# A change to a kernel

A Trainium2 kernel in raw Bass. Each change is traced through the code before it is run; then its result is given, and at the end why.

## The inputs

From the reference program:

~~~python
kernel_name = 'mk_flamingo_gated_d2_seqx_r8_9b69f9'
~~~

The reference program's inputs, by name, type and shape:

~~~text
x: float32 [32, 64, 128]
ctx_1024: float32 [32, 64, 128]
g_xattn: float32 [2]
g_ffn: float32 [2]
L0_xattn_Wq: float32 [128, 128]
L0_xattn_bq: float32 [128]
L0_xattn_Wk: float32 [128, 128]
L0_xattn_bk: float32 [128]
L0_xattn_Wv: float32 [128, 128]
L0_xattn_bv: float32 [128]
L0_xattn_Wo: float32 [128, 128]
L0_xattn_bo: float32 [128]
L0_ffn_Wr: float32 [128, 8]
L0_ffn_W1: float32 [8, 128, 512]
L0_ffn_b1: float32 [8, 512]
L0_ffn_W2: float32 [8, 512, 128]
L0_ffn_b2: float32 [8, 128]
L1_xattn_Wq: float32 [128, 128]
L1_xattn_bq: float32 [128]
L1_xattn_Wk: float32 [128, 128]
L1_xattn_bk: float32 [128]
L1_xattn_Wv: float32 [128, 128]
L1_xattn_bv: float32 [128]
L1_xattn_Wo: float32 [128, 128]
L1_xattn_bo: float32 [128]
L1_ffn_w_gate: float32 [352, 128]
L1_ffn_w_up: float32 [352, 128]
L1_ffn_w_down: float32 [128, 352]
~~~

## The kernel

This version passes the check below. Parts that the changes do not touch are left out, as marked.

~~~python
from contextlib import ExitStack
import numpy as np
import concourse.bass as bass
from concourse import mybir
F32 = mybir.dt.float32
I32 = mybir.dt.int32
ALU = mybir.AluOpType
ACT = mybir.ActivationFunctionType
AX = mybir.AxisListType.X
P = 128
B, S, D = 32, 64, 128
TILES = B * S // P
H, HD = 16, 8
E, FF, TOPK = 8, 512, 2
FC = FF // P
MLP = 352
MT = 3
BLK = 16
FINE = 2.0 ** 22
EPS = 1e-5
G4 = TILES // 4
PAIRS = TILES // 2
RPT = 2
MOE_TILES = (B * TOPK + E * (RPT - 1)) // RPT
SLOTS = RPT * MOE_TILES
NCOL = max(B, MOE_TILES)
NONE = B
WEXP = FF + FC * D + FC
DFT = 32
SPARE = RPT
ROWS = B + SPARE
RADIX = 64
FAR = 3.0e38
RPC = 4
CODES = SLOTS // RPC
CODE_MAX = RADIX ** RPC - 1
CTX_BANK = (4, 6, 7, 4)
TOP4 = 4
_COLS = [
# ... lines 40 to 46 left out
COL = {}
# ... lines 48 to 51 left out
NPAR = _n
NPAR_K, NPAR_A = COL["cos"][0], COL["wo0"][0]
class Steps:
    def __init__(self, eng, sem):
        self.eng, self.sem, self.base, self.n = eng, sem, 0, 0
    def at(self, base):
        self.base, self.n = base, 0
    def did(self, ins):
        ins.then_inc(self.sem, 1)
        self.n += 1
        return ins
    def mark(self, ins):
        self.did(ins)
        return self.base + self.n
    def after(self, count):
        self.eng.wait_ge(self.sem, count)
    def settle(self):
        self.eng.wait_ge(self.sem, self.base + self.n)
    def step(self, ins):
        self.did(ins)
        self.settle()
def build(nc, a):
    with ExitStack() as ctx:
        def sb(name, cols, dt=F32):
            return ctx.enter_context(nc.sbuf_tensor("s_" + name, [P] + list(cols), dt))
# ... lines 77 to 85 left out
        ps = ctx.enter_context(nc.psum_tensor("ps", [P, 8, 512], F32))
        def shaped(v, shape):
            if len(shape) == 1:
                return v
            names = "abcdef"[:len(shape)]
            return v.rearrange(f"p ({' '.join(names)}) -> p {' '.join(names)}", **dict(zip(names, shape)))
        def carve(start, *shape):
            return shaped(region[:, start:start + int(np.prod(shape))], shape)
        taken = [0]
        def sm(*shape):
            lo = taken[0]
            taken[0] += int(np.prod(shape))
            return shaped(small[:, lo:taken[0]], shape)
        def pc(name, parts=P):
            lo, hi = COL[name]
            return par[0:parts, lo:hi]
        def tile(v, t):
            return v[:, t, :] if isinstance(t, int) else v[:, bass.ds(t, 1), :].rearrange("p a d -> p (a d)")
# ... lines 104 to 124 left out
        NW = 2 * MT * P + MLP
        NB_W = NW // BLK
        wnat, wv, wm, wd_ = (carve(19712 + NW * i, NW) for i in range(4))
        wguT, wdT = carve(24320, 2 * MT * P), carve(25088, MT, D)
        xf, qf = carve(10240, TILES * P), carve(12288, B, 2, DFT)
        pp, pq = carve(14336, B, 2, DFT), carve(16384, B, 2, DFT)
# ... lines 131 to 140 left out
        hm, hd = ([carve(k + 2 * MLP * i, 2 * MLP) for i in range(2)] for k in range(12 * MLP, 20 * MLP, 4 * MLP))
        hT = [carve(7040 + 2 * MT * P * i, 2, MT, P) for i in range(2)]
        stats, mv, ve, rstd = sm(TILES, 6), sm(TILES, 2), sm(TILES), sm(TILES)
        negmean, shift, spare = sm(TILES), sm(TILES), sm(1)
# ... lines 145 to 157 left out
        NH = MLP // BLK
        hsc, hin = ([sm(2 * NH) for _ in range(3)] for _ in range(2))
        hmx = [sm(2 * NH, 2)[:, :, 0] for _ in range(3)]
        assert taken[0] <= 2136, taken[0]
        names = """ld_wk ld_par ld_x0 ld_x1 ld_ctx0 ld_ctx1 ld_ctx2 q_raw q_turned ld_rest ld_ctxn ld_wall ld_ffn kbd_first kbd_second kbd_done spare_zero vbd_zero vbd_half hmask_ready bias_rows bias_product bias_ready x_biased gates preloaded
# ... lines 163 to 170 left out
        y1_done y1_ready o_done x3_done
        xn_d xv_done xm_done xd_done xq_done xqt_done xqt_used gate_done gu_done sg_done hh_done hv_done hm_done hd_done hq_done ht_done ht_used dn_done x4_done out_done dve_d""".split()
        m = {n: ctx.enter_context(nc.semaphore(n)) for n in names}
        x_sem = [m["ld_x0"], m["ld_x1"]]
# ... lines 175 to 195 left out
        def powers(pool, g0, g1):
            ln["pool"] += 1
            pool.wait_ge(m["ve_ready"], 2 * ln["pool"])
            pool.tensor_tensor(rstd[:, g0:g1], ve[:, g0:g1], pc("half")[:, g0:g1], ALU.pow).then_inc(m["pow_done"], 1)
            pool.wait_ge(m["pow_done"], ln["pool"])
            pool.tensor_tensor(shift[:, g0:g1], negmean[:, g0:g1], rstd[:, g0:g1], ALU.mult).then_inc(m["rstd_ready"], 1)
        def blocks(z):
            return z.rearrange("p (n k) -> p n k", k=BLK)
        def spread(z, nblk):
            return z.unsqueeze(2).broadcast_to([P, nblk, BLK])
        def fp4_scale(eng, st, src, nblk, amax, sc, inv, v):
            st.step(eng.tensor_reduce(amax, blocks(src), AX, ALU.max, apply_absolute_value=True))
            st.step(eng.tensor_scalar(sc, amax, FINE / 6.0, FINE * 1e-12, ALU.mult, ALU.max))
            st.step(eng.reciprocal(inv, sc))
            return fp4_shrunk(eng, blocks(v), blocks(src), spread(inv, nblk))
        def fp4_shrunk(eng, out, src, inv):
            return eng.scalar_tensor_tensor(out, src, 1.0 - 2.0 ** -24, inv, ALU.mult, ALU.mult)
        def fp4_off(eng, out, mag, z):
            return eng.scalar_tensor_tensor(out, mag, 1.5, z, ALU.max, ALU.subtract)
        def fp4_round(eng, st, v, mag, diff):
            st.step(fp4_off(eng, diff, mag, v))
            return fp4_off(eng, diff, mag, diff)
        def fp4_unscale(eng, diff, sc, nblk, out):
            return eng.tensor_tensor(blocks(out), blocks(diff), spread(sc, nblk), ALU.mult)
        @block.sync
        def _(sp):
            xs = a["x"].rearrange("(t u) s d -> (u s) t d", u=2)
            sp.dma_start(par[:, 0:NPAR_K], a["par"][:, 0:NPAR_K]).then_inc(m["ld_wk"], 16)
            sp.dma_start(ctxS[:, 0:8 * S], a["ctxT"][:, 0:8 * S]).then_inc(m["ld_ctx0"], 16)
            sp.dma_start(par[:, NPAR_K:NPAR_A], a["par"][:, NPAR_K:NPAR_A]).then_inc(m["ld_par"], 16)
            sp.dma_start(ctxS[:, 8 * S:16 * S], a["ctxT"][:, 8 * S:16 * S]).then_inc(m["ld_ctx1"], 16)
            sp.dma_start(x[:, 0:TILES // 2, :], xs[:, 0:TILES // 2, :]).then_inc(m["ld_x0"], 16)
            sp.dma_start(ctxS[:, 16 * S:B * S], a["ctxT"][:, 16 * S:B * S]).then_inc(m["ld_ctx2"], 16)
            sp.dma_start(x[:, TILES // 2:TILES, :], xs[:, TILES // 2:TILES, :]).then_inc(m["ld_x1"], 16)
            sp.dma_start(par[:, NPAR_A:NPAR], a["par"][:, NPAR_A:NPAR]).then_inc(m["ld_rest"], 16)
            sp.dma_start(ctxN[:], a["ctx"].rearrange("(t u) s d -> (u s) t d", u=2)).then_inc(m["ld_ctxn"], 16)
            for e in range(E):
                sp.dma_start(wall[:, e, :], a["wall"][e]).then_inc(m["ld_wall"], 16)
            sp.wait_ge(m["x1_done"], TILES)
            sp.dma_start(wnat, a["ffn"]).then_inc(m["ld_ffn"], 16)
            sp.wait_ge(m["ld_wall"], 16 * E)
            sp.wait_ge(m["experts_ready"], 1)
            def feed(j):
                e = sp.value_load(experts[0:1, j:j + 1], min_val=0, max_val=E - 1)
                if j >= 6:
                    sp.wait_ge(m["y2_done"], j - 5)
                sp.dma_start(wbuf[j % 6], wall[:, bass.ds(e, 1), :].rearrange("p a w -> p (a w)")).then_inc(w_sem[j % 6], 16)
            for j in range(MOE_TILES):
                feed(j)
            out = a["out"].rearrange("(q t u) s d -> q (u s) t d", t=2, u=2)
            for q in range(PAIRS):
                sp.wait_ge(m["x4_done"], q + 1)
                sp.dma_start(out[q], x[:, 2 * q:2 * q + 2, :]).then_inc(m["out_done"], 16)
            sp.wait_ge(m["out_done"], 16 * PAIRS)
        @block.gpsimd
        def _(pool):
# ... lines 252 to 258 left out
            def bias_rows():
                pool.wait_ge(m["ld_rest"], 16)
                pool.tensor_copy(bvrep, pc("bv_col")[:, H:H + 1].broadcast_to([P, P])).then_inc(m["bias_rows"], 1)
                pool.tensor_copy(borow, pc("ident")[:, H:H + 1].broadcast_to([P, P])).then_inc(m["bias_rows"], 1)
            def head_blocks(g):
                pool.wait_ge(m["rope_sum"], g + 1)
                pool.wait_ge(m["s_done"], 4 * (g - 1))
                cols = kT[:, 8 * g:8 * g + 8, :].rearrange("p b s -> p (b s)")
                for j in range(8):
                    pool.tensor_scalar(kbd[g % 2][:, j, :], cols, hmask[:, j:j + 1], None, ALU.mult).then_inc(m["kbd_done"], 1)
# ... lines 269 to 277 left out
            def bias_added(g):
                pool.wait_ge(m["xn_a_late" if g >= 2 else "xn_a"], 4 * (g % 2) + 4)
                pool.wait_ge(m["bias_ready"], 1)
                pool.tensor_tensor(x[:, 4 * g:4 * g + 4, :], x[:, 4 * g:4 * g + 4, :],
                                   bout.unsqueeze(1).broadcast_to([P, 4, D]), ALU.add).then_inc(m["x_biased"], 1)
            def late_queries(g):
                for j, table in enumerate(("cos", "sin")):
                    pool.wait_ge(m["q_raw"], 2 * (g - 2) + j + 1)
                    pool.tensor_tensor(qraw[g - 2][j], qraw[g - 2][j], pc(table).unsqueeze(1).broadcast_to([P, 8, S]),
                                       ALU.mult).then_inc(m["q_turned"], 1)
                pool.wait_ge(m["q_turned"], 2 * (g - 1))
                pool.tensor_tensor(qT[:, 8 * g:8 * g + 8, :], qraw[g - 2][0], qraw[g - 2][1], ALU.add).then_inc(m["rope_sum"], 1)
# ... lines 290 to 302 left out
            pool.wait_ge(m["packed_ready"], 1)
            def gather(first, last):
                for i in range(first, last):
                    code = pool.value_load(packed[0:1, i:i + 1], min_val=0, max_val=CODE_MAX)
                    rows = [((code // RADIX ** k) % RADIX).with_bounds(min_val=0, max_val=ROWS - 1) for k in range(RPC)]
# ... lines 308 to 314 left out
            pool.wait_ge(m["wsc_ready"], 1)
            pool.tensor_tensor(blocks(wv), blocks(wnat), spread(win, NB_W), ALU.mult).then_inc(m["wv_ready"], 1)
            gather(6, 7)
            pool.wait_ge(m["wabs_ready"], 1)
            pool.tensor_tensor(blocks(wm), blocks(wm), spread(win, NB_W), ALU.mult).then_inc(m["wm_ready"], 1)
            gather(7, 8)
            pool.wait_ge(m["wm_ready"], 1)
            pool.tensor_scalar(wm, wm, FINE, 1.5, ALU.mult, ALU.max).then_inc(m["wm_ready"], 1)
            gather(8, 10)
            pool.wait_ge(m["wv_ready"], 1)
# ... lines 325 to 336 left out
            def values_added(q):
                pool.wait_ge(m["of_done"], 2 * q + 2)
                pool.tensor_tensor(of1[:, 2 * q:2 * q + 2, :], of1[:, 2 * q:2 * q + 2, :], of2[:, 2 * q:2 * q + 2, :],
                                   ALU.add).then_inc(m["of_ready"], 1)
            def x_unscale(g):
                pool.wait_ge(m["xd_done"], g + 1)
                fp4_unscale(pool, qd[g % 2], xsc[g % 2], 4 * D // BLK, qv[g % 2]).then_inc(m["xq_done"], 1)
            for q in range(PAIRS):
                values_added(q)
            powers(pool, 0, 4)
# ... lines 347 to 350 left out
            x_unscale(1)
            for q in range(1, PAIRS + 1):
                u = (q - 1) % 2
                pool.wait_ge(m["hd_done"], q)
                if q >= 3:
                    pool.wait_ge(m["ht_done"], q - 2)
                fp4_unscale(pool, hd[u], hsc[(q - 1) % 3], 2 * NH, hq[u].rearrange("p a n -> p (a n)")).then_inc(m["hq_done"], 1)
                if q in (2, 4):
                    x_unscale(q // 2 + 1)
        @block.scalar
        def _(act):
            def preload(function):
                act.activation(spare, pc("gate")[:, 0:1], function).then_inc(m["preloaded"], 1)
                preloads.append(function)
                act.wait_ge(m["preloaded"], len(preloads))
# ... lines 366 to 368 left out
            def values_kept(r):
                act.wait_ge(m["v_done"], r + 1)
                for half in range(2):
                    rows = slice(S * half, S * half + S)
                    src = ps[rows, 4 + r % 2, :].rearrange("p (b c h d) -> p b c h d", b=4, c=8, h=2)[:, :, :, half, :]
                    lo = (HD + 1) * half
                    act.copy(vbd[rows, 4 * r:4 * r + 4, :, lo:lo + HD], src).then_inc(m["v_used"], 1)
            def x_transposed(g):
                act.wait_ge(m["tr1"], g + 1)
                act.copy(xt[:, 512 * g:512 * g + 512], ps[:, 6 + g % 2, :]).then_inc(m["tr1_used"], 1)
            act.wait_ge(m["vbd_zero"], 2)
            act.wait_ge(m["vbd_half"], 2)
# ... lines 381 to 384 left out
            x_transposed(1)
            def key_blocks(g, first, last):
                act.wait_ge(m["hmask_ready"], 2)
                act.wait_ge(m["rope_sum"], g + 1)
                cols = kT[:, 8 * g:8 * g + 8, :].rearrange("p b s -> p (b s)")
                for j in range(first, last):
                    act.activation(kbd[g][:, j, :], cols, ACT.Identity, scale=hmask[:, j:j + 1]).then_inc(m["kbd_second" if g else "kbd_first"], 1)
            def late_projection(g):
                act.wait_ge(m["proj"], G4 + g + 1)
                col = COL["bias0"][0]
                for j in range(2):
                    act.activation(qraw[g - 2][j].rearrange("p b s -> p (b s)"), ps[:, 2 * g + j, :], ACT.Identity,
                                   bias=par[:, col + j:col + j + 1]).then_inc(m["q_raw"], 1)
# ... lines 398 to 405 left out
            def exponent(t):
                act.wait_ge(m["s_sub"], t + 1)
                act.activation(pr[t % 2], ssub[t % 2].rearrange("p h s -> p (h s)"), ACT.Exp, scale=scale).then_inc(m["exp_done"], 1)
            def probs_turned(t):
                for half in range(2):
                    act.wait_ge(m["tp_done"], 2 * t + (half + 1))
                    act.copy(pT[t % 2][:, 4 * half:4 * half + 4, :].rearrange("p a c -> p (a c)"),
                             ps[:, 4 + half, :]).then_inc(m["pt_done"], 1)
            def output_turned(t):
                act.wait_ge(m["at_done"], t + 1)
                act.copy(anT[t % 2], ps[:, 6 + t % 2, 2 * P:3 * P]).then_inc(m["at_copied"], 1)
            def context_turned(g):
                act.wait_ge(m["cf_done"], g + 1)
                act.copy(ctxF[:, 512 * g:512 * g + 512], ps[:, CTX_BANK[g], :]).then_inc(m["cf_used"], 1)
            def tokens_turned(g):
                act.wait_ge(m["tr2"], g + 1)
                act.copy(xt[:, 512 * g:512 * g + 512], ps[:, g, :]).then_inc(m["tr2_used"], 1)
            def kv_turned(n):
                act.wait_ge(m["kv_done"], n + 1)
                z, bank = (kf, 6 + n % 2) if n < G4 else (vf, 2 + n % 2)
                act.copy(z[:, 8 * (n % G4):8 * (n % G4) + 8].rearrange("p b c s -> p (b c s)"), ps[:, bank, :]).then_inc(m["kv_used"], 1)
            late_projection(2)
            exponent(0)
# ... lines 429 to 456 left out
            def gelu(j):
                act.wait_ge(m["h_done"], j + 1)
                for c in range(FC):
                    ins = act.activation(hg[j % 3][:, c, :], ps[:, j % 3, RPT * S * c:RPT * S * (c + 1)], ACT.Gelu,
                                         bias=wbuf[j % 6][:, FF + FC * D + c:FF + FC * D + c + 1])
                ins.then_inc(m["hg_done"], 1)
# ... lines 463 to 468 left out
            def weights_turned(g):
                act.wait_ge(m["wq_tr"], g + 1)
                dst = wdT.rearrange("p c d -> p (c d)") if g == 2 else wguT[:, MT * P * g:MT * P * (g + 1)]
                src = ps[:, 2 + g % 2, 0:MT * P]
                ins = act.activation(dst, src, ACT.Identity, scale=tg[:, 3:4]) if g == 2 else act.copy(dst, src)
                ins.then_inc(m["wq_used"], 1)
            def x_turned(g):
                act.wait_ge(m["xf_done"], g + 1)
                act.copy(xf[:, 512 * g:512 * g + 512], ps[:, 2 * (g % 2), :]).then_inc(m["xf_used"], 1)
            def sums_read(k):
                act.wait_ge(m["hs_done"], k + 1)
                if k:
                    act.wait_ge(m["hs_turned"], k)
                act.copy(cfs.rearrange("p k c -> p (k c)"), ps[:, 4 + k, :]).then_inc(m["hs_read"], 1)
            def sums_turned(k):
                act.wait_ge(m["hs_turned"], k + 1)
                if k:
                    act.wait_ge(m["corr_done"], k)
                act.copy(cfT.rearrange("p n c -> p (n c)"), ps[:, 6, 0:2 * P]).then_inc(m["cf_ready"], 1)
            def exp_lead(k):
                act.wait_ge(m["lead_ready"], k + 1)
                act.activation(ec, lead, ACT.Exp).then_inc(m["lead_exp"], 1)
            def turn_gx(k):
                act.wait_ge(m["lags_turned"], k + 1)
                if k:
                    act.wait_ge(m["g_done"], 4 * k)
                act.copy(gx, ps[:, 4 + 2 * k, 0:P].rearrange("p (t h) -> p t h", h=H).unsqueeze(3).broadcast_to([P, TILES // 2, H, HD])
                         ).then_inc(m["gx_ready"], 1)
            def y1_turned(g):
                act.wait_ge(m["y1_done"], g + 1)
                act.copy(y1.rearrange("p a b -> p (a b)"), ps[:, 4, :]).then_inc(m["y1_ready"], 1)
            kv_turned(2)
            kv_turned(3)
# ... lines 502 to 506 left out
            sums_turned(0)
            kv_turned(4)
            exp_lead(0)
            sums_read(1)
            sums_turned(1)
            turn_gx(0)
            kv_turned(5)
            exp_lead(1)
            kv_turned(6)
            turn_gx(1)
            kv_turned(7)
            preload(ACT.Silu)
            weights_turned(0)
            weights_turned(1)
            y1_turned(0)
            weights_turned(2)
            y1_turned(1)
            def turned_x(g):
                act.wait_ge(m["xqt_done"], g + 1)
                if g >= 2:
                    act.wait_ge(m["gu_done"], 2 * (g - 1))
                act.copy(xqT[g % 2], ps[:, 0, :]).then_inc(m["xqt_used"], 1)
            def silu(q):
                act.wait_ge(m["gate_done"], q + 1)
                act.activation(sg[q % 2], ps[:, 1:3, 0:MLP], ACT.Silu).then_inc(m["sg_done"], 1)
            def magnitude(q):
                act.wait_ge(m["hv_done"], q + 1)
                if q >= 2:
                    act.wait_ge(m["hd_done"], q - 1)
                act.activation(hm[q % 2], hh[q % 2].rearrange("p a n -> p (a n)"), ACT.Abs, scale=FINE).then_inc(m["hm_done"], 1)
            def x_magnitude(g):
                act.wait_ge(m["xv_done"], g + 1)
                if g >= 2:
                    act.wait_ge(m["xd_done"], g - 1)
                act.activation(qm[g % 2], qv[g % 2], ACT.Abs, scale=FINE).then_inc(m["xm_done"], 1)
            normalise(act, 0, 4, m["xn_d"], 11)
            y1_turned(2)
            normalise(act, 4, 8, m["xn_d"], 12)
            x_magnitude(0)
            y1_turned(3)
            turned_x(0)
            normalise(act, 8, 12, m["xn_d"], 13)
            silu(0)
            x_magnitude(1)
            normalise(act, 12, 16, m["xn_d"], 14)
            def finish(q):
                act.wait_ge(m["dn_done"], q + 1)
                act.copy(x[:, 2 * q:2 * q + 2, :].rearrange("p t d -> p (t d)"), ps[:, 7, 0:2 * D]).then_inc(m["x4_done"], 1)
            for q in range(PAIRS + 2):
                if q + 1 < PAIRS:
                    silu(q + 1)
                if q < PAIRS:
                    magnitude(q)
                if q in (1, 3):
                    x_magnitude((q + 3) // 2)
                if q >= 2:
                    finish(q - 2)
                if 1 <= q <= PAIRS:
                    act.wait_ge(m["ht_done"], q)
                    act.copy(hT[(q - 1) % 2].rearrange("p a k b -> p a (k b)"), ps[:, 5:7, 0:MT * P]).then_inc(m["ht_used"], 1)
                if q in (0, 2, 4):
                    turned_x(q // 2 + 1)
        @block.vector
        def _(dve):
            st = Steps(dve, m["dve_a"])
            dve.memset(vbd[0:S, :, :, HD + 1:2 * HD + 2], 0.0).then_inc(m["vbd_zero"], 1)
            dve.memset(vbd[0:S, :, :, HD:HD + 1], 1.0).then_inc(m["vbd_zero"], 1)
            dve.wait_ge(m["ld_par"], 16)
            dve.tensor_reduce(hsum, pc("ident").rearrange("p (h d) -> p h d", d=HD), AX, ALU.add).then_inc(m["hmask_ready"], 1)
            dve.wait_ge(m["hmask_ready"], 1)
            dve.tensor_tensor(hmask, hsum[:, 0:8], hsum[:, 8:H], ALU.add).then_inc(m["hmask_ready"], 1)
            for r in range(G4 + 2):
                if r in (1, 2):
                    dve.wait_ge(x_sem[r - 1], 16)
                    ln_stats(dve, st, 8 * (r - 1), 8 * r)
                col = COL["bias0"][0] + (2 if r < G4 else 0)
                dve.wait_ge(m["proj"], r + 1)
                if r >= 2:
                    dve.wait_ge(m["rope_sum"], r - 1)
                for j, table in enumerate(("cos", "sin")):
                    dve.scalar_tensor_tensor(
                        rt[r % 2][j], ps[:, 2 * (r % 2) + j, :].rearrange("p (b s) -> p b s", s=S), par[:, col + j:col + j + 1],
                        pc(table).unsqueeze(1).broadcast_to([P, 8, S]), ALU.add, ALU.mult).then_inc(m["rope_half"], 1)
                if r == 2:
                    dve.wait_ge(m["rope_sum"], 1)
                    dve.wait_ge(m["hmask_ready"], 2)
                    for j in range(4):
                        dve.tensor_scalar(kbd[0][:, j, :], kT[:, 0:8, :].rearrange("p b s -> p (b s)"), hmask[:, j:j + 1], None,
                                          ALU.mult).then_inc(m["kbd_first"], 1)
                if r == 3:
                    normalise(dve, TILES // 2, TILES, m["xn_a_late"], 2)
            def scores(u):
                return ps[:, 2 * u:2 * u + 2, :].rearrange("p a (h k) -> p (a h) k", k=S)
            def values_out(u):
                return ps[:, 6 + u, 0:H * (HD + 1)].rearrange("p (h d) -> p h d", d=HD + 1)
            def row_max(t):
                dve.wait_ge(m["s_done"], t + 1)
                dve.tensor_reduce(mx[t % 2], scores(t % 2), AX, ALU.max).then_inc(m["mx_done"], 1)
            def subtract(t):
                dve.wait_ge(m["mx_done"], t + 1)
                if t >= 2:
                    dve.wait_ge(m["exp_done"], t - 1)
                else:
                    dve.wait_ge(m["rope_sum"], G4 + 1 + t)
                dve.tensor_tensor(ssub[t % 2], scores(t % 2), mx[t % 2].unsqueeze(2).broadcast_to([P, H, S]),
                                  ALU.subtract).then_inc(m["s_sub"], 1)
            def inverse_sums(t):
                dve.wait_ge(m["pv_done"], t + 1)
                dve.reciprocal(rl[t % 2], values_out(t % 2)[:, :, HD]).then_inc(m["rl_done"], 1)
            def divide(t):
                dve.wait_ge(m["rl_done"], t + 1)
                dve.tensor_tensor(an[t % 2].rearrange("p (h d) -> p h d", d=HD), values_out(t % 2)[:, :, 0:HD],
                                  rl[t % 2].unsqueeze(2).broadcast_to([P, H, HD]), ALU.mult).then_inc(m["an_done"], 1)
            def add_out(t):
                dve.wait_ge(m["y_done"], t + 1)
                dve.wait_ge(m["x_biased"], t // 4 + 1)
                dve.scalar_tensor_tensor(x[:, t, :], ps[:, 6 + t % 2, 3 * P:4 * P], tg[:, 0:1], x[:, t, :],
                                         ALU.mult, ALU.add).then_inc(m["x1_done"], 1)
# ... lines 625 to 651 left out
            def pool_group(g):
                dve.wait_ge(m["tr2_used"], g + 1)
                dve.tensor_reduce(pooled[:, 8 * g:8 * g + 8], xt[:, 512 * g:512 * g + 512].rearrange("p (b s) -> p b s", s=S),
                                  AX, ALU.add).then_inc(m["pooled_ready"], 1)
            pool_group(0)
            normalise(dve, TILES - 1, TILES, m["xn_b_late"], 6)
# ... lines 658 to 660 left out
            dve.wait_ge(m["route_mm"], 1)
            sr.step(dve.tensor_scalar(lg[0:B], ps[0:B, 1, 0:E], 1.0 / S, None, ALU.mult))
            sr.step(dve.max(lmax[0:B], lg[0:B]))
            sr.step(dve.max_index(lidx[0:B], lmax[0:B], lg[0:B]))
            sr.step(dve.tensor_copy(lidf[0:B], lidx[0:B, 0:2]))
            for k in range(2):
                sr.did(dve.tensor_scalar(oh[0:B, k, :], pc("iota_e", B), lidf[0:B, k:k + 1], None, ALU.is_equal))
# ... lines 668 to 671 left out
            sr.did(dve.tensor_copy(rank[0:B], ps[0:B, 2, 0:E]))
            sr.step(dve.tensor_scalar(tcol[0:E], ps[0:E, 1, 0:NCOL], 1.0 / RPT, (RPT - 1) / (2.0 * RPT), ALU.mult, ALU.add))
            dve.tensor_scalar(tcol[0:E], tcol[0:E], 1.5 * 2 ** 23, 1.5 * 2 ** 23, ALU.add, ALU.subtract).then_inc(m["route_in"], 1)
            dve.wait_ge(m["le_ready"], 1)
            sr.step(dve.tensor_scalar(ls[0:B], le[0:B], 1.0, None, ALU.add))
            sr.step(dve.reciprocal(lw[0:B, 0:1], ls[0:B]))
            dve.wait_ge(m["route_mm"], 3)
            dve.tensor_tensor(tend[0:E], ps[0:E, 2, P:P + MOE_TILES], pc("iota_j", E), ALU.is_le).then_inc(m["route_in"], 1)
            sr.step(dve.scalar_tensor_tensor(base2[0:B], ps[0:B, 0, 0:E], float(RPT), rank[0:B], ALU.mult, ALU.add))
            for k in range(2):
                sr.did(dve.tensor_tensor(slot_t[0:B, k, :], oh[0:B, k, :], base2[0:B], ALU.mult))
            sr.settle()
            sr.step(dve.tensor_reduce(slot_k[0:B], slot_t[0:B], AX, ALU.add))
            dve.wait_ge(m["route_mm"], 4)
            dve.tensor_scalar(experts[0:1], ps[0:1, 3, 0:MOE_TILES], float(E - 1), None, ALU.min).then_inc(m["experts_ready"], 1)
# ... lines 687 to 689 left out
            dve.tensor_tensor(ohb[0:B], ohs[0:B, 0, :], ohs[0:B, 1, :], ALU.add).then_inc(m["route_in"], 1)
            sr.step(dve.tensor_tensor(lw[0:B, 1:2], le[0:B], lw[0:B, 0:1], ALU.mult))
            dve.wait_ge(m["route_mm"], 5)
            sr.step(dve.scalar_tensor_tensor(pk[0:1], ps[0:1, 0, 0:SLOTS], 0.0, pc("spare", 1), ALU.is_equal, ALU.mult))
            sr.step(dve.scalar_tensor_tensor(pk[0:1], ps[0:1, 0, 0:SLOTS], float(NONE), pk[0:1], ALU.add, ALU.add))
            slot = pk[0:1].rearrange("p (j k) -> p j k", k=RPC)
            high = slot[:, :, RPC - 1]
            for k in reversed(range(RPC - 1)):
                sr.step(dve.scalar_tensor_tensor(pk1[0:1], high, float(RADIX), slot[:, :, k], ALU.mult, ALU.add))
                high = pk1[0:1]
            dve.tensor_copy(packed[0:1], pk1[0:1]).then_inc(m["packed_ready"], 1)
            sr.did(dve.tensor_scalar(wt[0:B], oh[0:B, 0, :], lw[0:B, 0:1], None, ALU.mult))
            sr.step(dve.tensor_scalar(ohw[0:B], ohs[0:B, 0, :], lw[0:B, 0:1], None, ALU.mult))
            dve.scalar_tensor_tensor(wt[0:B], oh[0:B, 1, :], lw[0:B, 1:2], wt[0:B], ALU.mult, ALU.add).then_inc(m["wt_ready"], 1)
            dve.scalar_tensor_tensor(ohw[0:B], ohs[0:B, 1, :], lw[0:B, 1:2], ohw[0:B], ALU.mult, ALU.add).then_inc(m["wt_ready"], 1)
# ... lines 705 to 714 left out
            def rows_of(i):
                code = dve.value_load(packed[0:1, i:i + 1], min_val=0, max_val=CODE_MAX)
                return [((code // RADIX ** k) % RADIX).with_bounds(min_val=0, max_val=ROWS - 1) for k in range(RPC)]
# ... lines 718 to 726 left out
            for i in range(CODES):
# ... lines 728 to 731 left out
                if i == 1:
                    dve.wait_ge(m["ld_ffn"], 16)
                    sr.did(dve.tensor_reduce(wmx, blocks(wnat), AX, ALU.max, apply_absolute_value=True))
                if i == 2:
                    sr.settle()
                    sr.step(dve.tensor_scalar(wsc, wmx, FINE / 6.0, FINE * 1e-12, ALU.mult, ALU.max))
                    sr.did(dve.reciprocal(win, wsc))
                if i == 3:
# ... lines 740 to 743 left out
            def group(z, g):
                return z[:, 4 * g:4 * g + 4, :].rearrange("p t d -> p (t d)")
            def moe_out(g):
                dve.wait_ge(m["x2_tr"], g + 1)
                dve.scalar_tensor_tensor(group(x, g), ps[:, 4 + g % 2, :], tg[:, 1:2], group(x, g),
                                         ALU.mult, ALU.add).then_inc(m["x2_done"], 1)
                dve.wait_ge(m["x2_done"], g + 1)
                ln_stats(dve, dc, 4 * g, 4 * g + 4)
            def products(g):
                rows = slice(8 * g, 8 * g + 8)
                dve.wait_ge(m["q_done"], g + 1)
                dve.wait_ge(m["kv_used"], g + 1)
                qps = ps[:, 2 * (g % 2) + 1, :].rearrange("p (b c s) -> p b c s", c=2, s=DFT)
                for z, k in ((pp, kf[:, rows]), (pq, kf[:, rows, ::-1, :])):
                    dve.tensor_tensor(z[:, rows], qps, k, ALU.mult).then_inc(m["pp_done"], 1)
            def best_lags(k):
# ... lines 760 to 762 left out
                for b in range(2):
                    dc.did(dve.max(v8[:, b, :], corr[:, b, :]))
                dc.settle()
                dve.tensor_tensor(lead, corr, v8[:, :, 0:1].broadcast_to([P, 2, S]), ALU.subtract).then_inc(m["lead_ready"], 1)
                dc.step(dve.memset(v8[:, :, TOP4:8], FAR))
                for b in range(2):
                    dc.did(dve.match_replace(rest[:, b, :], v8[:, b, :], corr[:, b, :], -FAR))
                dc.settle()
                dve.wait_ge(m["lead_exp"], k + 1)
                dc.step(dve.scalar_tensor_tensor(sel, rest, -0.5 * FAR, ec, ALU.is_le, ALU.mult))
                dc.step(dve.tensor_reduce(s4, sel, AX, ALU.add))
                dc.step(dve.reciprocal(s4, s4))
                if k:
                    dve.wait_ge(m["lags_turned"], k)
                dve.tensor_tensor(gw, sel, s4.unsqueeze(2).broadcast_to([P, 2, S]), ALU.mult).then_inc(m["lags_ready"], 1)
            def roll_values(q):
                dve.wait_ge(m["kv_used"], G4 + q // 2 + 1)
                dve.wait_ge(m["g_done"], q + 1)
                rows = slice(4 * q, 4 * q + 4)
                for z, (o, v) in enumerate(((of1, vf[:, rows]), (of2, vf[:, rows, ::-1, :]))):
                    gps = ps[:, q % 2, :].rearrange("p (t z u c s) -> p z t u c s", t=2, z=2, u=2, c=2)[:, z]
                    dve.tensor_tensor(o[:, 2 * q:2 * q + 2, :], gps, v, ALU.mult).then_inc(m["of_done"], 1)
            def bias_added(g):
                dve.wait_ge(m["bo_scaled"], 1)
                dve.wait_ge(*((m["xn_c_late"], 4) if g == 3 else (m["xn_c"], 4 * g + 4)))
                dve.tensor_tensor(x[:, 4 * g:4 * g + 4, :], x[:, 4 * g:4 * g + 4, :],
                                  bo1g.unsqueeze(1).broadcast_to([P, 4, D]), ALU.add).then_inc(m["bo_added"], 1)
            for g in range(G4):
                moe_out(g)
            dve.tensor_scalar(bo1g, pc("bo1"), tg[:, 2:3], None, ALU.mult).then_inc(m["bo_scaled"], 1)
            products(0)
            bias_added(0)
            products(1)
            bias_added(1)
            products(2)
            bias_added(2)
            bias_added(3)
            products(3)
            best_lags(0)
            best_lags(1)
            for q in range(PAIRS):
                roll_values(q)
            dd = Steps(dve, m["dve_d"])
            def attention_out(g):
                dve.wait_ge(m["bo_added"], g + 1)
                dve.wait_ge(m["o_done"], g + 1)
                dve.scalar_tensor_tensor(group(x, g), ps[:, 5, :], tg[:, 2:3], group(x, g), ALU.mult, ALU.add).then_inc(m["x3_done"], 1)
            def x_stats(g):
                dve.wait_ge(m["x3_done"], g + 1)
                ln_stats(dve, dd, 4 * g, 4 * g + 4)
            def x_scale(g):
                u = g % 2
                dve.wait_ge(m["xn_d"], 4 * g + 4)
                if g >= 2:
                    dve.wait_ge(m["xqt_done"], g - 1)
                fp4_scale(dve, dd, xn[:, 4 * g:4 * g + 4, :].rearrange("p t d -> p (t d)"), 4 * D // BLK,
                          xmx[u], xsc[u], xin[u], qv[u]).then_inc(m["xv_done"], 1)
            def x_round(g):
                dve.wait_ge(m["xm_done"], g + 1)
                fp4_round(dve, dd, qv[g % 2], qm[g % 2], qd[g % 2]).then_inc(m["xd_done"], 1)
            def pair_step(q):
                u, w, n3 = q % 2, (q - 1) % 2, q % 3
                first, second = q < PAIRS, 1 <= q <= PAIRS
                if first:
                    dve.wait_ge(m["sg_done"], q + 1)
                    dve.wait_ge(m["gu_done"], q + 1)
                    dve.tensor_tensor(hh[u], sg[u], ps[:, 3:5, 0:MLP], ALU.mult).then_inc(m["hh_done"], 1)
                if first:
                    if q >= 3:
                        dve.wait_ge(m["hq_done"], q - 2)
                    dve.wait_ge(m["hh_done"], q + 1)
                    flat = hh[u].rearrange("p a n -> p (a n)")
                    dd.step(dve.tensor_reduce(hmx[n3], blocks(flat), AX, ALU.max, apply_absolute_value=True))
                    dd.step(dve.tensor_scalar(hsc[n3], hmx[n3], FINE / 6.0, FINE * 1e-12, ALU.mult, ALU.max))
                    dd.step(dve.reciprocal(hin[n3], hsc[n3]))
                if second:
                    dve.wait_ge(m["hm_done"], q)
                    dd.step(fp4_off(dve, hd[w], hm[w], hh[w].rearrange("p a n -> p (a n)")))
                    fp4_off(dve, hd[w], hm[w], hd[w]).then_inc(m["hd_done"], 1)
                if first:
                    fp4_shrunk(dve, blocks(flat), blocks(flat), spread(hin[n3], 2 * NH)).then_inc(m["hv_done"], 1)
            def out_and_stats(g):
                attention_out(g)
                x_stats(g)
            out_and_stats(0)
            out_and_stats(1)
            x_scale(0)
            x_round(0)
            out_and_stats(2)
            out_and_stats(3)
            x_scale(1)
            for q in range(PAIRS + 1):
                pair_step(q)
                if q in (0, 2, 4):
                    x_round(q // 2 + 1)
                if q in (1, 3):
                    x_scale((q + 3) // 2)
        @block.tensor
        def _(pe):
            mm, tr = pe.matmul, pe.transpose
            ident = pc("ident")
            def project(r):
                src = ctxT if r < G4 else shaped(xt[:, 0:B * S], (B, S))
                cols = src[:, 8 * (r % G4):8 * (r % G4) + 8, :].rearrange("p b s -> p (b s)")
                if r >= 2:
                    pe.wait_ge(m["rope_half"], 2 * (r - 1))
                w = ("wk0", "wk0r") if r < G4 else ("wq0", "wq0r")
                mm(ps[:, 2 * (r % 2), :], pc(w[0]), cols, start=True, stop=True)
                mm(ps[:, 2 * (r % 2) + 1, :], pc(w[1]), cols, start=True, stop=True).then_inc(m["proj"], 1)
            def values(r):
                if r >= 2:
                    pe.wait_ge(m["v_used"], 2 * (r - 1))
                for k in range(4):
                    for half in range(2):
                        ins = mm(ps[S * half:S * half + S, 4 + r % 2, D * k:D * k + D], ctxT[:, 4 * r + k, :], pc("wv0"),
                                 start=True, stop=True)
                ins.then_inc(m["v_done"], 1)
            def turn(g, src, bank, done):
                for k in range(4):
                    ins = tr(ps[:, bank, P * k:P * k + P], src[:, 4 * g + k, :], ident)
                ins.then_inc(done, 1)
            pe.wait_ge(m["spare_zero"], 1)
            zero = xt[:, B * S:ROWS * S]
            for _ in range(8):
                mm(ps[:, 7, 0:P], zero, zero, start=True, stop=True)
            pe.wait_ge(m["ld_wk"], 16)
            pe.wait_ge(m["ld_ctx0"], 16)
            project(0)
            pe.wait_ge(m["ld_par"], 16)
            values(0)
            values(1)
            pe.wait_ge(m["ld_ctx1"], 16)
            project(1)
            values(2)
            values(3)
            pe.wait_ge(m["ld_ctx2"], 16)
# ... lines 899 to 914 left out
            def late_project(g):
                pe.wait_ge(m["tr1_used"], g + 1 if g == 2 else G4)
                pe.wait_ge(m["v_used"], 4 * G4)
                cols = xt[:, 512 * g:512 * g + 512]
                mm(ps[:, 2 * g, :], pc("wq0"), cols, start=True, stop=True)
                mm(ps[:, 2 * g + 1, :], pc("wq0r"), cols, start=True, stop=True).then_inc(m["proj"], 1)
            def keep_clock(n, bank):
                for _ in range(n):
                    mm(ps[:, bank, 3 * P:4 * P], ident, pc("dft"), start=True, stop=True)
# ... lines 924 to 966 left out
            def turn_output(t):
                pe.wait_ge(m["an_done"], t + 1)
                tr(ps[:, 6 + t % 2, 2 * P:3 * P], an[t % 2], ident).then_inc(m["at_done"], 1)
            def project_out(t):
                pe.wait_ge(m["at_copied"], t + 1)
                mm(ps[:, 6 + t % 2, 3 * P:4 * P], anT[t % 2], pc("wo_t"), start=True, stop=True).then_inc(m["y_done"], 1)
            def normalised(t):
                if t < 8:
                    pe.wait_ge(m["xn_b"], t + 1)
                elif 12 <= t < TILES - 1:
                    pe.wait_ge(m["xn_b"], t - 3)
                else:
                    pe.wait_ge(m["xn_b_late"], t - 7 if t < 12 else 5)
            def pool_tokens(first, last):
                for t in range(first, last):
                    normalised(t)
                    ins = mm(ps[:, 5, 2 * (t - 8):2 * (t - 8) + 2], xn[:, t, :], pc("dft")[:, 0:P:S], start=True, stop=True)
                return ins
            def turn_tokens(g):
                for k in range(4):
                    normalised(4 * g + k)
                pe.wait_ge(m["s_sub"], TILES - 1 + g // 2)
                turn(g, xn, g, m["tr2"])
# ... lines 990 to 1011 left out
            project_out(TILES - 1)
            def context_tiles(first, last):
                pe.wait_ge(m["ld_ctxn"], 16)
                for n in range(first, last):
                    g = n // 4
                    if n == 4 or n == 8:
# ... lines 1018 to 1023 left out
            def frequency_bias(bank, n, rows=slice(0, 8)):
                pe.wait_ge(m["bias64_ready"], 1)
                out = ps[:, bank, :].rearrange("p (b c s) -> p b c s", c=2, s=DFT)[:, rows, 0, 0]
                return mm(out, ident, b64[:, n, rows], start=False, stop=True)
            def context_kv(n, first=0, last=4):
                bank = 6 + n % 2 if n < G4 else 2 + n % 2
                if first == 0:
                    pe.wait_ge(m["cf_used"], (2, 3, 3, G4)[n] if n < G4 else G4)
                    if 2 <= n < G4 or n >= G4 + 2:
# ... lines 1033 to 1037 left out
                lo = 512 * (n % G4)
                mm(ps[:, bank, P * first:P * last], pc("wk1" if n < G4 else "wv1"), ctxF[:, lo + P * first:lo + P * last], start=True, stop=False)
                ins = frequency_bias(bank, 1 + n // G4, slice(2 * first, 2 * last))
                if last == 4:
                    ins.then_inc(m["kv_done"], 1)
# ... lines 1043 to 1077 left out
            def hidden(j):
# ... lines 1079 to 1087 left out
                ins.then_inc(m["h_done"], 1)
            def second(j):
                w = wbuf[j % 6]
                pe.wait_ge(m["hg_done"], j + 1)
# ... lines 1092 to 1101 left out
            for j in range(MOE_TILES):
                if j + 2 < MOE_TILES:
                    hidden(j + 2)
                second(j)
            def turn_weights(g):
                pe.wait_ge(m["wq_ready"], 1)
                pe.wait_ge(*((m["wq_used"], 1) if g == 2 else (m["kv_used"], 7 + g)))
                for k in range(MT):
                    if g < 2:
                        ins = tr(ps[:, 2 + g % 2, P * k:P * k + P], wv[:, P * (MT * g + k):P * (MT * g + k) + P], ident)
                    else:
                        n = min(P, MLP - P * k)
                        lo = 2 * MT * P + P * k
                        ins = tr(ps[0:n, 2, P * k:P * k + P], wv[:, lo:lo + n], ident)
                ins.then_inc(m["wq_tr"], 1)
            def turn_experts(g):
                pe.wait_ge(m["acc_done"], SLOTS)
                if g >= 2:
                    pe.wait_ge(m["x2_done"], g - 1)
                for k in range(4):
                    ins = tr(ps[:, 4 + g % 2, P * k:P * k + P], acc[:, 8 * g + 2 * k:8 * g + 2 * k + 2, :].rearrange("p b s -> p (b s)"), ident)
                ins.then_inc(m["x2_tr"], 1)
# ... lines 1124 to 1130 left out
            def queries(g):
                pe.wait_ge(m["xf_used"], g + 1)
                if g >= 2:
                    pe.wait_ge(m["pp_done"], 2 * (g - 1))
                mm(ps[:, 2 * (g % 2) + 1, :], pc("wq1"), xf[:, 512 * g:512 * g + 512], start=True, stop=False)
                frequency_bias(2 * (g % 2) + 1, 0).then_inc(m["q_done"], 1)
# ... lines 1137 to 1155 left out
            def correlate(h):
                pe.wait_ge(m["cf_ready"], h + 1)
                pe.wait_ge(*((m["corr_read"], h) if h else (m["kv_used"], G4)))
                for n, w in enumerate(("idft_p", "idft_r")):
                    ins = mm(ps[:, 7, 0:P], cfT[:, n, :], pc(w), start=(n == 0), stop=(n == 1))
                ins.then_inc(m["corr_done"], 1)
# ... lines 1162 to 1185 left out
            def turn_lags(h):
                pe.wait_ge(m["lags_ready"], h + 1)
                pe.wait_ge(*((m["cf_ready"], 2) if h else (m["hs_read"], 1)))
                tr(ps[:, 4 + 2 * h, 0:P], gw.rearrange("p b s -> p (b s)"), ident).then_inc(m["lags_turned"], 1)
            def lag_index(t):
                return 2 * (t % 4) + t // 4 % 2
# ... lines 1192 to 1199 left out
            def out_product(g):
                pe.wait_ge(m["of_ready"], 2 * g + 2)
                pe.wait_ge(*((m["y1_ready"], g) if g else (m["gx_ready"], 1)))
                for k in range(4):
                    ins = mm(ps[:, 4, P * k:P * k + P], of1[:, 4 * g + k, :], pc("wo1"), start=True, stop=True)
                ins.then_inc(m["y1_done"], 1)
            def out_tokens(g):
                pe.wait_ge(m["y1_ready"], g + 1)
                if g:
                    pe.wait_ge(m["x3_done"], g)
                mm(ps[:, 5, :], pc("idft_o"), y1.rearrange("p a b -> p (a b)"), start=True, stop=True).then_inc(m["o_done"], 1)
# ... lines 1211 to 1223 left out
            out_tokens(0)
            spectrum(6)
            spectrum(7)
            out_product(1)
            turn_weights(2)
            out_tokens(1)
            out_product(2)
            out_tokens(2)
            out_product(3)
            out_tokens(3)
            keep_clock(4, 7)
            def turn_x(g):
                pe.wait_ge(m["xq_done"], g + 1)
                if g:
                    pe.wait_ge(m["xqt_used"], g)
                for k in range(4):
                    ins = tr(ps[:, 0, P * k:P * k + P], qv[g % 2][:, P * k:P * k + P], ident)
                ins.then_inc(m["xqt_done"], 1)
            def gate_up(q):
                pe.wait_ge(m["xqt_used"], q // 2 + 1)
                pe.wait_ge(*((m["sg_done"], q) if q else (m["of_done"], 2 * PAIRS)))
                pe.wait_ge(m["wq_used"], 3)
                for n in range(2):
                    if n:
                        pe.wait_ge(*((m["hh_done"], q) if q else (m["y1_ready"], G4)))
                    for t in range(2):
                        lo = P * (2 * (q % 2) + t)
                        ins = mm(ps[:, 1 + 2 * n + t, 0:MLP], xqT[(q // 2) % 2][:, lo:lo + P], wguT[:, MT * P * n:MT * P * n + MLP],
                                 start=True, stop=True)
                    ins.then_inc(m["gu_done" if n else "gate_done"], 1)
            def turn_h(q):
                pe.wait_ge(m["hq_done"], q + 1)
                if q:
                    pe.wait_ge(m["ht_used"], q)
                else:
                    pe.wait_ge(m["x3_done"], G4)
                for t in range(2):
                    for k in range(MT):
                        n = min(P, MLP - P * k)
                        ins = tr(ps[0:n, 5 + t, P * k:P * k + P], hq[q % 2][:, t, P * k:P * k + n], ident)
                ins.then_inc(m["ht_done"], 1)
            def down(q):
                pe.wait_ge(m["ht_used"], q + 1)
                if q:
                    pe.wait_ge(m["x4_done"], q)
                mm(ps[:, 7, 0:2 * D], ident, x[:, 2 * q:2 * q + 2, :].rearrange("p t d -> p (t d)"), start=True, stop=False)
                for t in range(2):
                    for k in range(MT):
                        n = min(P, MLP - P * k)
                        ins = mm(ps[:, 7, D * t:D * t + D], hT[q % 2][0:n, t, k, :], wdT[0:n, k, :],
                             start=False, stop=(t == 1 and k == MT - 1))
                ins.then_inc(m["dn_done"], 1)
            turn_x(0)
            keep_clock(2, 7)
            gate_up(0)
            for q in range(PAIRS + 2):
                if q + 1 < PAIRS:
                    gate_up(q + 1)
                if q >= 2:
                    down(q - 2)
                if 1 <= q <= PAIRS:
                    turn_h(q - 1)
                if q < 2:
                    keep_clock(4, 7)
                if PAIRS - 2 <= q <= PAIRS:
                    keep_clock(9 if q == PAIRS - 2 else 3, 0)
                if q in (0, 2, 4):
                    turn_x(q // 2 + 1)
def _constants():
    c = {}
    f = np.float32
    c["ident"] = np.eye(P)
    inv = 1.0 / 10000.0 ** (np.arange(0, HD, 2, dtype=f) / f(HD)).astype(f)
    ang = np.arange(S, dtype=f)[None] * np.tile(np.concatenate([inv, inv]).astype(f), H)[:, None]
    sign = np.where(np.arange(P) % HD < HD // 2, -1.0, 1.0)[:, None]
    c["cos"], c["sin"] = np.cos(ang.astype(np.float64)), np.sin(ang.astype(np.float64)) * sign
    sel = np.zeros((P, P))
    for r in range(P):
        q = r % 32
        h = q // 8 if q < 16 else q - 16 if q < 18 else 0
        sel[32 * (r // 32) + 16 + h, r] = 1.0
    c["sel"] = sel
    c["iota_e"] = np.tile(np.arange(E), (P, 1))
    c["iota_s"] = np.tile(np.arange(SLOTS), (P, 1))
    c["spare"] = np.tile(np.arange(SLOTS) % RPT, (P, 1))
    c["iota_j"] = np.tile(np.arange(MOE_TILES), (P, 1))
    c["iota_t"] = np.tile(np.arange(S), (P, 1))
    c["half"] = np.full((P, TILES), -0.5)
    c["ones"] = np.ones((P, P))
    r = np.arange(P)[:, None]
    c["before_b"] = r < np.arange(B)[None]
    c["before_e"] = r < np.arange(E)[None]
    c["upto_e"] = r <= np.arange(E)[None]
    c["bcol"] = r - float(NONE)
    j, t = np.arange(DFT)[:, None], np.arange(S)[None]
    th = 2 * np.pi * ((j * t) % S) / S
    alt = (-1.0) ** np.arange(S)
    cos, sin = np.cos(th), np.sin(th)
    fwd = np.concatenate([cos, -sin])
    fwd[DFT] = alt
    back = np.concatenate([2 * cos, -2 * sin]) / S
    back[0], back[DFT] = 1.0 / S, alt / S
    ip = np.concatenate([2 * cos, 2 * cos]) / S / HD
    ip[0], ip[DFT] = 1.0 / S / HD, alt / S / HD
    ir = np.concatenate([2 * sin, -2 * sin]) / S / HD
    ir[0] = ir[DFT] = 0.0
    g1 = np.concatenate([cos, cos])
    g1[DFT] = alt
    g2 = np.concatenate([-sin, sin])
    g2[0] = g2[DFT] = 0.0
    two = np.eye(2)
    c["dft"] = np.kron(two, fwd.T)
    c["idft_p"], c["idft_r"], c["idft_o"] = np.kron(two, ip), np.kron(two, ir), np.kron(two, back)
    c["dft_g"] = np.concatenate([np.kron(two, g1.T), np.kron(two, g2.T)], axis=1)
    heads = np.zeros((P, 15 * H))
    heads[np.arange(P), 7 * H + np.arange(P) // HD] = 1.0
    c["heads"] = heads
    return {k: np.asarray(v, f) for k, v in c.items()}
def kernel(**inputs):
    import concourse.bacc as bacc
    from concourse.bass_utils import run_bass_kernel_spmd as run
    z = {k: np.ascontiguousarray(v) for k, v in inputs.items()}
    partner = np.arange(D) ^ (HD // 2)
# ... lines 1347 to 1355 left out
    cols["gate"] = np.tile(np.stack([z["g_xattn"], z["g_ffn"]], axis=1).reshape(1, 4), (P, 1))
# ... lines 1357 to 1367 left out
    cols["bo1"] = np.tile(z["L1_xattn_bo"], (P, 1))
# ... lines 1369 to 1374 left out
    wall[:, :, FF + FC * D:] = z["L0_ffn_b1"].reshape(E, FC, P).transpose(0, 2, 1)
    ffn = np.zeros((P, 2 * MT * P + MLP), np.float32)
    for n, k in enumerate(("gate", "up")):
        w = np.zeros((MT * P, D), np.float32)
        w[0:MLP] = z["L1_ffn_w_" + k]
        ffn[:, MT * P * n:MT * P * (n + 1)] = w.reshape(MT, P, D).transpose(1, 0, 2).reshape(P, MT * D)
    ffn[:, 2 * MT * P:] = z["L1_ffn_w_down"]
    arrays = {
        "par": par, "x": z["x"], "ctx": z["ctx_1024"],
# ... lines 1384 to 1386 left out
    a = {k: nc.dram_tensor(k, v.shape, mybir.dt.from_np(v.dtype), kind="ExternalInput").ap() for k, v in arrays.items()}
    a["out"] = nc.dram_tensor("out", (B, S, D), F32, kind="ExternalOutput").ap()
# ... lines 1389 to 1392 left out
~~~

## The check

Each version is built for the chip and then run in the instruction-level simulator with its race detector on. The run must end, and the outputs must be finite and agree with the reference within bounds. A version can fail by a data race, a semaphore race, a deadlock, NaN or inf, wrong values, a read of memory that it has not written, or a refusal by the build. The simulator fills memory that was never written with NaN and refuses most reads of bytes that still belong to an earlier tile.

## Change 1, to the kernel above

~~~diff
--- before.py
+++ after.py
@@ -559,13 +559,14 @@
                     magnitude(q)
                 if q in (1, 3):
                     x_magnitude((q + 3) // 2)
+                if q >= 3:
+                    finish(q - 3)
                 if q >= 2:
-                    finish(q - 2)
-                if 1 <= q <= PAIRS:
-                    act.wait_ge(m["ht_done"], q)
-                    act.copy(hT[(q - 1) % 2].rearrange("p a k b -> p a (k b)"), ps[:, 5:7, 0:MT * P]).then_inc(m["ht_used"], 1)
+                    act.wait_ge(m["ht_done"], q - 1)
+                    act.copy(hT[q % 2].rearrange("p a k b -> p a (k b)"), ps[:, 5:7, 0:MT * P]).then_inc(m["ht_used"], 1)
                 if q in (0, 2, 4):
                     turned_x(q // 2 + 1)
+            finish(PAIRS - 1)
         @block.vector
         def _(dve):
             st = Steps(dve, m["dve_a"])
@@ -822,25 +823,25 @@
                 fp4_round(dve, dd, qv[g % 2], qm[g % 2], qd[g % 2]).then_inc(m["xd_done"], 1)
             def pair_step(q):
                 u, w, n3 = q % 2, (q - 1) % 2, q % 3
-                first, second = q < PAIRS, 1 <= q <= PAIRS
-                if first:
+                if q < PAIRS:
                     dve.wait_ge(m["sg_done"], q + 1)
                     dve.wait_ge(m["gu_done"], q + 1)
                     dve.tensor_tensor(hh[u], sg[u], ps[:, 3:5, 0:MLP], ALU.mult).then_inc(m["hh_done"], 1)
-                if first:
                     if q >= 3:
                         dve.wait_ge(m["hq_done"], q - 2)
                     dve.wait_ge(m["hh_done"], q + 1)
                     flat = hh[u].rearrange("p a n -> p (a n)")
-                    dd.step(dve.tensor_reduce(hmx[n3], blocks(flat), AX, ALU.max, apply_absolute_value=True))
+                    k = dd.mark(dve.tensor_reduce(hmx[n3], blocks(flat), AX, ALU.max, apply_absolute_value=True))
+                    dd.after(k)
                     dd.step(dve.tensor_scalar(hsc[n3], hmx[n3], FINE / 6.0, FINE * 1e-12, ALU.mult, ALU.max))
                     dd.step(dve.reciprocal(hin[n3], hsc[n3]))
-                if second:
+                    fp4_shrunk(dve, blocks(flat), blocks(flat), spread(hin[n3], 2 * NH)).then_inc(m["hv_done"], 1)
+                if 1 <= q <= PAIRS:
                     dve.wait_ge(m["hm_done"], q)
+                    if q >= 3:
+                        dve.wait_ge(m["hq_done"], q - 2)
                     dd.step(fp4_off(dve, hd[w], hm[w], hh[w].rearrange("p a n -> p (a n)")))
                     fp4_off(dve, hd[w], hm[w], hd[w]).then_inc(m["hd_done"], 1)
-                if first:
-                    fp4_shrunk(dve, blocks(flat), blocks(flat), spread(hin[n3], 2 * NH)).then_inc(m["hv_done"], 1)
             def out_and_stats(g):
                 attention_out(g)
                 x_stats(g)
@@ -1276,19 +1277,19 @@
             turn_x(0)
             keep_clock(2, 7)
             gate_up(0)
-            for q in range(PAIRS + 2):
+            for q in range(PAIRS + 3):
+                if q >= 3:
+                    down(q - 3)
                 if q + 1 < PAIRS:
                     gate_up(q + 1)
-                if q >= 2:
-                    down(q - 2)
-                if 1 <= q <= PAIRS:
-                    turn_h(q - 1)
+                if 2 <= q <= PAIRS + 1:
+                    turn_h(q - 2)
+                if q in (0, 2, 4):
+                    turn_x(q // 2 + 1)
                 if q < 2:
                     keep_clock(4, 7)
                 if PAIRS - 2 <= q <= PAIRS:
                     keep_clock(9 if q == PAIRS - 2 else 3, 0)
-                if q in (0, 2, 4):
-                    turn_x(q // 2 + 1)
 def _constants():
     c = {}
     f = np.float32
~~~

### Trace

**Step 1: the hunks.**
- ACT loop: `finish` goes from `q - 2` to `q - 3`. The `hT` copy goes from iterations 1..8 to 2..9 (banks 5 and 6, `ht_done`, `ht_used`). `finish(PAIRS - 1)` follows the loop (bank 7, `x`, `x4_done`).
- DVE `pair_step`: `first`/`second` become inline tests. The reduce uses `dd.mark`/`dd.after`. `fp4_shrunk` (`hh`, `hv_done`) moves ahead of the two `fp4_off` calls (`hd`, `hd_done`). A wait on `hq_done` is added.
- PE loop: 11 trips. `down(q - 3)` comes first and `turn_h(q - 2)` is one trip later. `turn_x` moves ahead of `keep_clock`.

**Step 2: trip counts, PAIRS = 8.** ACT copies run at q = 2..9, giving 8 increments of `ht_used`. Pair p is copied at q = p+2, so `hT[q % 2]` equals `hT[p % 2]`, which `down(p)` reads. `finish` runs 0..6 for q = 3..9, then 7. PE runs `turn_h` 0..7 at q = 2..9 and `down` 0..7 at q = 3..10. No pair is missed or repeated.

**Step 3: `dd.mark` and `dd.after`.** `mark` increments and returns `self.base + self.n`, and `after` waits for that value. That is exactly what `step` does with `settle`. The local `k` shadows nothing that `pair_step` uses later, and `flat` is used only inside the `q < PAIRS` branch.

**Step 4: does the earlier shrink corrupt `hh`?** In trip q it rewrites `hh[q%2]` in place. The reduce that reads `hh` has been waited for, and the reciprocal that writes `hin[n3]` is a `dd.step`. The `fp4_off` after it reads `hh[(q-1)%2]`, the other buffer. Its contents come from trip q-1's shrink, ordered by `hv_done` = q, then `magnitude(q-1)`, then `wait_ge(m["hm_done"], q)`. The next write of `hh[q%2]` is in trip q+2. Trip q+1 has by then waited `hm_done` q+1 for the ACT read and settled the first `fp4_off`; the second does not read `hh`.

**Step 5: `hd`, `hm`, `hsc`.** Trip 3 writes `hd[0]` for pair 2. The earlier reader is Pool's unscale of pair 0, closed by `hq_done` ≥ 1. Trip 8 writes `hd[1]` for pair 7 over pair 5, and the new wait asks `hq_done` ≥ 6, which is pair 5. `magnitude(q)` overwrites `hm[q%2]` after `hd_done` ≥ q-1, meaning pair q-2 is finished. `hsc[q%3]` was last read for pair q-3, and the retained `hq_done` ≥ q-2 stands before its write.

**Step 6: `hT` reuse.** Could ACT overwrite `hT[p%2]` while `down(p-2)` reads it? The copy of pair p sits at q = p+2, after `finish(p-1)` for p ≥ 1, which waits `dn_done` ≥ p. `down(p-2)` is completion number p-1. Pair 2's copy at q = 4 follows `finish(1)`, `dn_done` ≥ 2, so `down(0)` is over. Pair 7's follows `dn_done` ≥ 7. The delayed `finish` still covers it.

**Step 7: PSUM banks.** Banks 5 and 6: `turn_h(p)` waits `ht_used` ≥ p, so copy p-1 has finished, and ACT waits `ht_done` ≥ q-1 = p+1 before it reads. Bank 7: `down(p)` waits `x4_done` ≥ p, and its accumulation is contiguous in the PE stream, with no `keep_clock` inside. In the PE loop `keep_clock(4, 7)` runs only at q = 0 and 1, before `down(0)` at q = 3. Bank 0: `keep_clock(9, 0)` at q = 6 comes after `gate_up(6)` at q = 5, which waited `xqt_used` ≥ 4, so the last ACT read is over. This matters because the Trainium skill's PSUM page makes two engines on one bank and quadrant a collision even at different columns. Banks 1 to 4 keep their `sg_done` and `hh_done` waits.

**Step 8: `hq` and `x`.** Pool overwrites `hq[p%2]` after `ht_done` ≥ p-1, so `turn_h(p-2)` has finished reading. `down(p)` reads `x` before `finish(p)` writes it, ordered by `dn_done`. `turn_h(0)` at q = 2 waits `x3_done` ≥ 4 and precedes `down(0)` on PE. The output DMA waits `x4_done` ≥ q+1.

**Step 9: first trips, looking for a cycle.** PE q = 0: `gate_up(1)` needs `sg_done` 1 and `hh_done` 1. `turn_x(1)` needs `xq_done` 2, from Pool's `x_unscale(1)`, from `x_round(1)` after `pair_step(0)`, whose `xm_done` 2 comes before ACT's loop. PE q = 1: `gate_up(2)` needs `xqt_used` 2 from ACT trip 0. PE q = 2: `turn_h(0)` needs `hq_done` 1, from `pair_step(1)`; `turn_x(2)` needs `xd_done` 3, after `pair_step(2)`, which needs only `hm_done` 2 from ACT trip 1. ACT trip 2 then gets `ht_done` 1 and `xqt_done` 3.

**Step 10: a middle trip, q = 4.** `down(1)` needs `ht_used` 2 and `x4_done` 1, both from ACT trip 3. `gate_up(5)` needs `sg_done` 5 and `hh_done` 5. `turn_h(2)` needs `hq_done` 3: `hd_done` 3 and `ht_done` 1. `turn_x(3)` needs `xq_done` 4: Pool trip 4 needs `hd_done` 4 and `ht_done` 2, then `xd_done` 4 from `x_round(3)` after `pair_step(4)`. That needs `hm_done` 4 and `xm_done` 4, both from ACT trip 3. ACT trip 4 waits `gate_done` 6, `hv_done` 5, `dn_done` 2, `ht_done` 3 and `xqt_done` 4, all supplied by PE trip 4 and DVE trip 4 without needing later ACT work.

**Step 11: does the new wait or the tail block?** `pair_step(8)` waits `hq_done` 6; Pool trip 6 needs `hd_done` 6 and `ht_done` 4, the latter from `turn_h(3)` at PE q = 5. PE q = 9 needs `hq_done` 8, whose Pool trip needs `hd_done` 8 and `ht_done` 6. PE q = 10 needs `ht_used` 8 and `x4_done` 7, both from ACT trip 9. `finish(7)` then gets `dn_done` 8. The chain ends.

**Step 12: `turn_x` against `keep_clock`.** Only q = 0 has both among the moved ones, and they use banks 0 and 7. The `x_scale`, `x_round` and `turned_x` waits are unchanged: `x_scale(3)` waits `xqt_done` 2, and `turned_x(3)` waits `gu_done` 4.

**Step 13: unseen lines.** The carves of `hh`, `sg`, `hq`, `qv` and `xqT` are left out. The first write of `hT` moves only later in ACT's stream, and no first write moves ahead of a removed wait. No operand or shape changes, so no new legality question arises.

**Step 14: weighing.** Each reused buffer and bank keeps a covering wait, and first, middle and last trips make progress. The riskiest access is the `hT` copy against `down(p-2)`, closed by `finish(q - 3)` with its `dn_done` wait just before it. The arithmetic is unchanged. The forecast is a pass.

Verdict before the run: it passes the check (chance of passing: 94 in 100).

### Result

The version passed the check. It also gave the right result on a Trainium2 chip.

## Why change 1 passed

A near version failed with a data race:

~~~text
RaceCondition: Single-core race (core 0)
WRITE(s_region) without proper synchronization with prior op READ(s_region) which is Pool instruction #171, but this WRITE is only synchronized with Pool instructions through #170.
Prior Instruction I-1794 :  PL TensorTensor wait:S[ht_done]>=4 out=[dt.float32@s_region_set+3520:[[28480, 128], [1, 704]]] in=[dt.float32@s_region_set+6336:[[28480, 128], [1, 704]], dt.float32@s_small_set+1554:[[2136, 128], [1, 44], [0, 16]]] op=AluOpType.mult  update:S[hq_done]++1
[cut]
~~~

From that version to this one:

~~~diff
--- before.py
+++ after.py
@@ -560,6 +560,4 @@
                 if q in (1, 3):
                     x_magnitude((q + 3) // 2)
-                if q in (0, 2, 4):
-                    turned_x(q // 2 + 1)
                 if q >= 3:
                     finish(q - 3)
@@ -567,4 +565,6 @@
                     act.wait_ge(m["ht_done"], q - 1)
                     act.copy(hT[q % 2].rearrange("p a k b -> p a (k b)"), ps[:, 5:7, 0:MT * P]).then_inc(m["ht_used"], 1)
+                if q in (0, 2, 4):
+                    turned_x(q // 2 + 1)
             finish(PAIRS - 1)
         @block.vector
@@ -839,4 +839,6 @@
                 if 1 <= q <= PAIRS:
                     dve.wait_ge(m["hm_done"], q)
+                    if q >= 3:
+                        dve.wait_ge(m["hq_done"], q - 2)
                     dd.step(fp4_off(dve, hd[w], hm[w], hh[w].rearrange("p a n -> p (a n)")))
                     fp4_off(dve, hd[w], hm[w], hd[w]).then_inc(m["hd_done"], 1)
@@ -1277,12 +1279,12 @@
             gate_up(0)
             for q in range(PAIRS + 3):
+                if q >= 3:
+                    down(q - 3)
                 if q + 1 < PAIRS:
                     gate_up(q + 1)
+                if 2 <= q <= PAIRS + 1:
+                    turn_h(q - 2)
                 if q in (0, 2, 4):
                     turn_x(q // 2 + 1)
-                if q >= 3:
-                    down(q - 3)
-                if 2 <= q <= PAIRS + 1:
-                    turn_h(q - 2)
                 if q < 2:
                     keep_clock(4, 7)
~~~

The tight place is trip 8 of `pair_step`. With `w = 1` it writes `hd[1]` for pair 7, where pair 5 was. Pool reads pair 5 in its trip 6, so `hq_done` must reach 6. Trips 3 to 7 meet `dve.wait_ge(m["hq_done"], q - 2)` in the `q < PAIRS` branch. Trip 8 skips that branch and would inherit only trip 7's `hq_done` ≥ 5. The added wait asks for 6.

The near version lacked that line. Its message names Pool's read with `wait:S[ht_done]>=4`, which is trip 6. The input offset 6336 equals 16·352 + 704, which is `hd[1]`. The write is ordered "only" through Pool #170, the instruction before it, matching 5 against 6. The part of the message printed here does not show the writer; by the code it is trip 8's first `fp4_off`, the first write of `hd[1]` after Pool's trip 6 reads pair 5.

The kernel before the change needed no such line. There ACT copied `hT` in trip 6 after `ht_done` ≥ 6, and `turn_h(5)` had waited `hq_done` ≥ 6. `magnitude(7)` and `hm_done` 8 followed. Moving the copy one trip later left only `ht_done` ≥ 5 before `magnitude(7)`. The deciding rule, that a slot's writer must be ordered after its last reader on another engine, comes from the message and the code.

The trace in hindsight. The forecast was right. Step 5 decided it: trip 8 writes pair 7 over pair 5 and the new wait asks `hq_done` ≥ 6. Step 14 gave the riskiest place as `hT`, while the near run broke at `hd[1]`.

Step 9 is false where it says of `pair_step(2)` "which needs only `hm_done` 2". It also waits `sg_done` ≥ 3 and `gu_done` ≥ 3. Both are supplied without a cycle, by `silu(2)` in ACT trip 1 and `gate_up(2)` in PE trip 1.

The pass settles the doubts about a cycle and about the tail trips. Step 13 left the unprinted carves open, and the pass in the simulator raised nothing there.

To carry over. When a consumer is moved one trip later in a software pipeline, recheck each reused buffer that was protected only through that consumer's wait, above all in the last trip, where a guarded branch and its waits are skipped.
